# A change to a kernel

A Trainium2 kernel in raw Bass. Each change is traced through the code before it is run; then its result is given, and at the end why.

## The inputs

From the reference program:

~~~python
kernel_name = 'mk_decoder_postln_d1_seqx_r4_37e981'
~~~

The reference program's inputs, by name, type and shape:

~~~text
x: float32 [16, 128, 256]
ctx_512: float32 [16, 128, 128]
itok_BxS2xS_0_7: int32 [16, 128, 128]
L0_attn_W_q: float32 [512, 256]
L0_attn_W_k: float32 [512, 256]
L0_attn_W_v: float32 [256, 256]
L0_attn_W_alpha_w: float32 [512, 256]
L0_attn_W_alpha_b: float32 [512]
L0_attn_W_o: float32 [256, 256]
L0_xattn_proj_in: float32 [8, 512, 256]
L0_xattn_proj_out: float32 [8, 256, 512]
L0_ffn_w1_w: float32 [1024, 256]
L0_ffn_w1_s: float32 [1024]
L0_ffn_w2_w: float32 [1024, 256]
L0_ffn_w2_s: float32 [1024]
L0_ffn_h1_w: float32 [1024, 1024]
L0_ffn_h1_s: float32 [1024]
L0_ffn_h2_w: float32 [1024, 1024]
L0_ffn_h2_s: float32 [1024]
L0_ffn_w3_w: float32 [256, 1024]
L0_ffn_w3_s: float32 [256]
~~~

## The kernel

This version passes the check below. Parts that the changes do not touch are left out, as marked.

~~~python
import math
from contextlib import ExitStack
import numpy as np
import concourse.bass as bass
from concourse import mybir
F32 = mybir.dt.float32
F32R = mybir.dt.float32r
I32 = mybir.dt.int32
ALU = mybir.AluOpType
ACT = mybir.ActivationFunctionType
AX_X = mybir.AxisListType.X
RMAX = bass.bass_isa.ReduceOp.max
P = 128
B, S, D = 16, 128, 256
H, DH = 8, 64
HD = H * DH
E, DX = 8, 512
F = 1024
DC, XC, FC = D // P, DX // P, F // P
J = 4
G = B // J
N = J * S
WP = 3 * HD + D
WX = DC * DX + XC * D
WF = 2 * DC * F + 2 * FC * F + FC * D
PIECE = 512
LN_EPS = 1e-5
EPS = 1e-8
SCALE = 1.0 / math.sqrt(DH)
LOWEST = -3.0e38
IDLE = 12
VANISH = EPS * 2.0 ** -26
PIECES = WF // PIECE
assert S == P and B * H == P and WF % PIECE == 0 and PIECES == 2 * (2 * 8 + 6)
def decoder_kernel(nc, x, xT, wproj, wo, wv_rows, wo_rows, alpha_b, ctx, itok, wx, wffn, ffn_s, w3_s, out):
    with ExitStack() as stack:
        base = [16512]
        def region(nbytes):
            at = base[0]
            base[0] += nbytes
            return at
        def at(name, offset, shape, dt=F32):
            return nc.alloc_sbuf_tensor_at(name, [P, *shape], dt, offset=offset)
        def at_r(name, offset, shape):
            return at(name, offset, shape, F32R)
        def both(name, offset, shape):
            return at(name + "_r", offset, shape, F32R), at(name + "_f", offset, shape)
        def sem(name):
            return stack.enter_context(nc.semaphore(name))
        o_x, o_xh, o_xl = region(B * D * 4), region(B * D * 4), region(B * D * 4)
        o_w, o_ha, o_hb = region(WF * 4), region(2 * FC * N * 4), region(2 * FC * N * 4)
        x_tok = at("x_tok", o_x, [B, D])
        xT_hi = at_r("xT_hi", o_xh, [DC, B * S])
        xT_lo = at_r("xT_lo", o_xl, [DC, B * S])
        def small(name, shape, dt=F32):
            return at(name, region(-(-4 * math.prod(shape) // 32) * 32), shape, dt)
        gates, ident, scales, neq = small("gates", [B, E]), small("ident", [P]), small("scales", [4, FC]), small("neq", [PIECES])
        expert_no = small("expert_no", [E])
        bn, mv, var_eps = small("bn", [J, 6]), small("mv", [J, 2]), small("var_eps", [J])
        rstd, neghalf, rstd_again = small("rstd", [J]), small("neghalf", [J]), small("rstd_again", [J])
        extremes, extreme, products = small("extremes", [3]), small("extreme", [3]), small("products", [2])
        wide_col, wide_all = small("wide_col", [1]), small("wide_all", [1])
        c_tok = small("c_tok", [B])
        flag, wide_flag = small("flag", [1], I32), small("wide_flag", [1], I32)
        stage = small("stage", [2, PIECE])
        assert base[0] <= 229344
        xs_hi = at_r("xs_hi", o_xh, [B, DC, S])
        xs_lo, x0T = both("xs_lo", o_xl, [B, DC, S])
        wp_hi = at_r("wp_hi", o_w, [DC, WP])
        wp_lo, wp_raw = both("wp_lo", o_w + 14336, [DC, WP])
        wo_hi = at_r("wo_hi", o_w + 28672, [DC, D])
        wo_lo, wo_raw = both("wo_lo", o_w + 30720, [DC, D])
# ... lines 73 to 88 left out
        v_rows = at("v_rows", o_w + 32768, [B, D])
        r_now, v_now, n_now, raw_now, mx_now, sg_now, w_row = (
            at(n, o_w + 49152 + 1024 * i, [D]) for i, n in enumerate(
                ["r_now", "v_now", "n_now", "raw_now", "mx_now", "sg_now", "w_row"]))
        r_heads = at("r_heads", o_w + 57344, [H, D])
        w_scratch = at("w_scratch", o_ha, [B, D])
        wx_hi = at_r("wx_hi", o_hb, [2, WX])
        wx_lo, wx_raw = both("wx_lo", o_hb + 2 * WX * 4, [2, WX])
        hx_hi = at_r("hx_hi", o_ha, [2, XC, N])
        hx_lo = at_r("hx_lo", o_ha + 2 * XC * N * 4, [2, XC, N])
        wf_hi, wf_raw = both("wf_hi", o_w, [WF])
        xf_hi, xf_wide = both("xf_hi", o_xh, [DC, N])
        xf_lo = at_r("xf_lo", o_xh + 4096, [DC, N])
        s3_b = at("s3_b", o_xh + 8192, [D])
# ... lines 103 to 110 left out
        bank = [stack.enter_context(nc.psum_tensor(f"bank{i}", [P, 512], F32)) for i in range(8)]
        v_dram = nc.dram_tensor("v_dram", (B, S, D), F32, kind="Internal").ap()
        r_dram = nc.dram_tensor("r_dram", (P, S, D), F32, kind="Internal").ap()
# ... lines 114 to 185 left out
        s_xTlo_ok = sem("xTlo_ok")
        s_up_mm = sem("up_mm")
        s_relu_ok = sem("relu_ok")
        s_hlo_ok = sem("hlo_ok")
        s_down_mm = sem("down_mm")
        s_gated_ok = sem("gated_ok")
        s_wxhi_ok = sem("wxhi_ok")
        s_wxlo_ok = sem("wxlo_ok")
        s_stage_used = sem("stage_used")
        s_st_cmp = sem("st_cmp")
        s_wide_c = sem("wide_c")
        s_wide_a = sem("wide_a")
        s_wide_f = sem("wide_f")
# ... lines 199 to 201 left out
        s_f_ve = sem("f_ve")
        s_f_rstd = sem("f_rstd")
# ... lines 204 to 228 left out
        def groups(eng, body, *more):
            with eng.Fori(0, G - 1) as g:
                body(g, False, *more)
            body(G - 1, True, *more)
        def groups_behind(eng, body):
            body(0, True, False)
            with eng.Fori(1, G - 1) as g:
                body(g, False, False)
            body(G - 1, False, True)
        def steps(eng, step):
            with eng.Fori(0, G - 1) as g:
                step(g, True)
            step(G - 1, False)
        def pairs_of_experts(eng, body):
            with eng.Fori(1, E // 2 - 1) as p:
                body(p, False)
            body(E // 2 - 1, True)
        IN, OUT = slice(0, DC * DX), slice(DC * DX, WX)
        COLS = {"q": (0, HD), "k": (HD, HD), "a": (2 * HD, HD), "v": (3 * HD, D)}
        UBANK = [bank[i] for i in (1, 2, 6, 7)]
        def row_products_dma(sp_, rows, done):
            with sp_.Fori(0, D) as i:
                sp_.wait_ge(s_fall_row, done + i + 1)
                sp_.dma_start(w_row[:, :], rows[bass.ds(i, 1), :].rearrange("o d -> (o d)").partition_broadcast(P)
                              ).then_inc(s_fall_rowin, 16)
# ... lines 254 to 272 left out
        def row_products(dve, dst, src, done):
            dve.sem_inc(s_fall_row, 1)
            with dve.Fori(0, D) as i:
                dve.wait_ge(s_fall_rowin, (done + i) * 16 + 16)
                for b in range(B):
                    last = dve.scalar_tensor_tensor(out=w_scratch[:, b], in0=src[:, b], scalar=1.0, in1=w_row[:, :], op0=ALU.mult, op1=ALU.mult,
                                                    accum_out=dst[:, b, bass.ds(i, 1)])
                last.then_inc(s_fall_row, 1)
            dve.wait_ge(s_fall_row, done // D * (D + 1) + D + 1)
# ... lines 282 to 330 left out
            def load_first(e):
                for i, part in enumerate((IN, OUT)):
                    sp_.dma_start(wx_raw[:, e, part], wx[e, :, part]).then_inc(wx_in[e][i], 16)
# ... lines 334 to 359 left out
            def load_expert(e, expert, units):
                sp_.wait_ge(s_up_mm, units * XC)
                sp_.dma_start(wx_raw[:, e, IN], wx[bass.ds(expert, 1), :, IN].rearrange("e p w -> p (e w)")).then_inc(wx_in[e][0], 16)
                sp_.wait_ge(s_down_mm, (units + 2) * J)
                sp_.dma_start(wx_raw[:, e, OUT], wx[bass.ds(expert, 1), :, OUT].rearrange("e p w -> p (e w)")).then_inc(wx_in[e][1], 16)
            load_expert(0, 2, 7)
            def pair(p, last):
                for u in range(8):
                    if not last or u < 6:
                        for i in range(2):
                            n = ((p - 1) * 8 + u) * 2 + i
                            sp_.wait_ge(s_stage_used, n + 1)
                            sp_.dma_start(stage[:, i], wffn[:, bass.ds(n * PIECE, PIECE)]).then_inc(stage_in[i], 16)
                    if u == 0:
                        load_expert(1, p * 2 + 1, p * 8)
                    if u == 4 and not last:
                        load_expert(0, p * 2 + 2, p * 8 + 4)
# ... lines 377 to 394 left out
        def _(pool):
# ... lines 396 to 403 left out
            def low_half(t):
                pool.wait_ge(s_xs_hi_ok, t + 1)
                tile = lambda x_: x_[:, bass.ds(t, 1)].rearrange("p o c s -> p (o c) s")
                pool.tensor_tensor(tile(xs_lo), tile(x0T), tile(xs_hi).bitcast(F32), ALU.subtract).then_inc(s_xs_lo_ok, 1)
            def low_v(n, g, c):
                pool.wait_ge(s_vhi_ok, n + 1)
                cols = bass.ds(g * N, N)
                pool.tensor_tensor(vT_lo[:, c, cols], vp[:, c], vT_hi[:, c, cols].bitcast(F32), ALU.subtract).then_inc(s_vlo_ok, 1)
            for j in range(J):
                low_half(j)
            def project(g, first, last):
                for j in range(J):
# ... lines 416 to 430 left out
                    elif not first and not last:
                        quarter = (g - 1) * 2 + j // 3
                        pool.wait_ge(s_wxhi_ok, quarter + 1)
                        a = bass.ds(quarter * (WX // 4), WX // 4)
                        pool.tensor_tensor(wx_lo[:, 0, a], wx_raw[:, 0, a], wx_hi[:, 0, a].bitcast(F32), ALU.subtract).then_inc(s_wxlo_ok, 1)
            groups_behind(pool, project)
            def expert_low(e, n):
                for c in range(4):
                    pool.wait_ge(s_wxhi_ok, n * 4 + c + 1)
                    a = slice(c * WX // 4, (c + 1) * WX // 4)
                    pool.tensor_tensor(wx_lo[:, e, a], wx_raw[:, e, a], wx_hi[:, e, a].bitcast(F32), ALU.subtract).then_inc(s_wxlo_ok, 1)
            def root(g):
                pool.wait_ge(s_ve_ok, g)
                pool.tensor_tensor(rstd[:, :], var_eps[:, :], neghalf[:, :], ALU.pow).then_inc(s_rstd_ok, 1)
            pool.wait_ge(s_ve_first, 1)
            pool.tensor_tensor(rstd[:, :], var_eps[:, :], neghalf[:, :], ALU.pow).then_inc(s_rstd_ok, 1)
            pool.wait_ge(s_again, 1)
            pool.tensor_tensor(rstd_again[:, :], var_eps[:, :], neghalf[:, :], ALU.pow).then_inc(s_again_ok, 1)
            pool.wait_ge(s_xn_ok, J)
            expert_low(1, 1)
            def step(g, front):
                if front:
                    root(g + 1)
            steps(pool, step)
            expert_low(0, 2)
            def pair(p, last):
                expert_low(1, p * 2 + 1)
                if not last:
                    expert_low(0, p * 2 + 2)
            pairs_of_experts(pool, pair)
            def ln_rstd(sem_in, sem_out, n, a=slice(0, J)):
                pool.wait_ge(sem_in, n)
                pool.tensor_tensor(rstd[:, a], var_eps[:, a], neghalf[:, a], ALU.pow).then_inc(sem_out, 1)
            ln_rstd(s_f_ve, s_f_rstd, 1)
            pool.wait_ge(s_wide_c, 1)
            pool.partition_all_reduce(wide_all[:, :], wide_col[:, :], P, RMAX).then_inc(s_wide_a, 1)
            pool.wait_ge(s_wide_f, 1)
            wide = pool.value_load(wide_flag[0:1, 0:1], min_val=0, max_val=1)
            def ffn(g, last, exact):
                if not last:
                    ln_rstd(s_f_ve, s_f_rstd, g + 2)
                for part in range(3 if last else 1):
                    ln_rstd(s_e_ve, s_e_rstd, g + 1 + part, (slice(0, 2), slice(2, 3), slice(3, 4))[part] if last else slice(0, J))
# ... lines 474 to 480 left out
        def _(act):
# ... lines 482 to 486 left out
            def high_half(t):
                tile = lambda x_: x_[:, bass.ds(t, 1)].rearrange("p o c s -> p (o c) s")
                act.activation(tile(xs_hi), tile(x0T), ACT.Copy).then_inc(s_xs_hi_ok, 1)
            def high_v(n, g, c):
                act.wait_ge(s_v_out, n + 3)
                act.activation(vT_hi[:, c, bass.ds(g * N, N)], vp[:, c], ACT.Copy).then_inc(s_vhi_ok, 1)
                act.wait_ge(s_vsize_ok, n + 2)
                act.activation(v_size[:, :], vp[:, c], ACT.Abs, accum_out=v_sizes[:, bass.ds(n, 1)]).then_inc(s_vsize_ok, 1)
            for n, name in enumerate("aqkv"):
                c0, cn = COLS[name]
                act.wait_ge(wp_in[n], 16)
                act.activation(wp_hi[:, :, c0:c0 + cn], wp_raw[:, :, c0:c0 + cn], ACT.Copy).then_inc(s_wp_hi_ok, 1)
                if n == 0:
                    act.wait_ge(s_x0T_in, 16)
                    for j in range(J):
                        high_half(j)
            def absolute(t, r):
                act.wait_ge(s_al_out, t + 3)
                act.wait_ge(s_sp_ok, t + 1)
                act.activation(sp[:, r], al[:, r], ACT.Abs).then_inc(s_abs_ok, 1)
            def exponential(t, r):
                act.wait_ge(s_abs_ok, t + 1)
                act.activation(sp[:, r], sp[:, r], ACT.Exp, scale=-1.0).then_inc(s_exp_ok, 1)
            def logarithm(t, r):
                act.wait_ge(s_exp_ok, t + 1)
                act.activation(sp[:, r], sp[:, r], ACT.Ln, bias=1.0).then_inc(s_ln_ok, 1)
            def project(g, first, last):
                for j in range(J):
# ... lines 515 to 543 left out
                    elif not first and not last:
                        for part in wx_in[0]:
                            act.wait_ge(part, 16)
                        a = bass.ds(((g - 1) * 2 + j // 3) * (WX // 4), WX // 4)
                        act.activation(wx_hi[:, 0, a], wx_raw[:, 0, a], ACT.Copy).then_inc(s_wxhi_ok, 1)
                    if j == 0 and last:
                        act.wait_ge(s_wo_in, 16)
                        act.activation(wo_hi[:, :, :], wo_raw[:, :, :], ACT.Copy).then_inc(s_wo_hi_ok, 1)
            groups_behind(act, project)
            def expert_high(e, n, parts=range(4)):
                for c in parts:
                    if c % 2 == 0:
                        act.wait_ge(wx_in[e][c // 2], (n - e) * 8 + 16)
                    a = slice(c * WX // 4, (c + 1) * WX // 4)
                    act.activation(wx_hi[:, e, a], wx_raw[:, e, a], ACT.Copy).then_inc(s_wxhi_ok, 1)
            for t in range(J):
                act.wait_ge(s_u_mm, t + 1)
                act.activation(u_sb[:, t], UBANK[t % 4][:, 0:D], ACT.Copy).then_inc(s_u_out, 1)
            act.wait_ge(s_tab_d, 2)
            act.activation(decT[:, :], decT[:, :], ACT.Exp).then_inc(s_tab_exp, 1)
            act.activation(betT[:, :], betT[:, :], ACT.Exp).then_inc(s_tab_exp, 1)
            for t in range(J, B):
                act.wait_ge(s_u_mm, t + 1)
                act.activation(u_sb[:, t], UBANK[t % 4][:, 0:D], ACT.Copy).then_inc(s_u_out, 1)
            expert_high(1, 1)
            def halves_x(g):
                for j in range(J):
                    act.wait_ge(s_xT_mm, g * J + j + 1)
                    act.activation(xT_hi[:, :, bass.ds((g * J + j) * S, S)], bank[4 + j][:, 0:D].rearrange("p (c s) -> p c s", c=DC),
                                   ACT.Copy).then_inc(s_xThi_ok, 1)
            def relu(unit, place, c, b):
                act.wait_ge(s_up_mm, unit * XC + c + 1)
                act.wait_ge(s_down_mm, (unit + 1) * J)
                act.activation(hx_hi[:, place, c], bank[b][:, :], ACT.Relu).then_inc(s_relu_ok, 1)
            def step(g, front):
                for c in range(XC):
                    relu(g * 2 + 1, 1, c, c % 2)
                    if c == 1:
                        if front:
                            halves_x(g + 1)
                        else:
                            expert_high(0, 2, (0, 1))
                for c in range(XC):
                    relu(g * 2 + 2, 0, c, c % 2)
                    if c == 1 and not front:
                        expert_high(0, 2, (2, 3))
            halves_x(0)
            for c in range(XC):
                relu(0, 0, c, 4 + c)
            steps(act, step)
            def keep(n0):
                for j in range(J):
                    act.wait_ge(s_f_xn, n0 + j + 1)
                    act.activation(x_tok[:, bass.ds(n0 + j, 1)].rearrange("p o d -> p (o d)"), xn2[:, j], ACT.Copy).then_inc(s_f_keep, 1)
            def norm2_T(n0, exact, done=s_f_xhi):
                for j in range(J):
                    act.wait_ge(s_f_T, n0 + j + 1)
                    src = bank[4 + j][:, 0:D].rearrange("p (c s) -> p c s", c=DC)
                    dst = (xf_hi if exact else xf_wide)[:, :, j * S:j * S + S]
                    act.activation(dst, src, ACT.Copy).then_inc(done, 1)
            def pair(p, last):
                for u in range(8):
                    if u < 7 or not last:
                        for c in range(XC):
                            relu(p * 8 + u + 1, (u + 1) % 2, c, c % 2)
                    if u == 1:
                        expert_high(1, p * 2 + 1)
                    if u == 5 and not last:
                        expert_high(0, p * 2 + 2)
                    if u == 7 and last:
                        keep(0)
                        norm2_T(0, True)
            pairs_of_experts(act, pair)
            act.wait_ge(s_wide_f, 1)
            wide = act.value_load(wide_flag[0:1, 0:1], min_val=0, max_val=1)
            def high(count, m):
                act.wait_ge(s_f_hf, count + 1 + 4)
                act.activation(ha_hi[:, m], hf[:, m % 3], ACT.Copy).then_inc(s_f_hi, 1)
            def ffn(g, last, exact):
                for n in range(3 * FC):
                    layer, m = divmod(n, FC)
                    if exact and n == FC:
                        high(g * FC + FC - 1, FC - 1)
                    act.wait_ge(s_f_mm, (g * 3 * FC + n) + 1)
                    if layer == 0:
                        act.wait_ge(s_f_hf, g * FC + m + 3)
                        act.activation(silu[:, m % 2], bank[2 * (m % 4)][:, :], ACT.Silu, scale=scales[:, 0, m:m + 1]).then_inc(s_f_silu, 1)
                        if exact and m > 0:
                            high(g * FC + m - 1, m - 1)
                    else:
                        b = bank[m % 4]
                        if exact:
                            scale = scales[:, 1 + layer, m:m + 1]
                            act.activation([hb_hi, ha_hi][layer - 1][:, m], b[:, :], ACT.Gelu, scale=scale).then_inc(s_f_hi, 1)
                            act.wait_ge(s_f_lo, g * 3 * FC + n + 1)
                            act.activation(hf[:, n % 3], b[:, :], ACT.Gelu, scale=scale).then_inc(s_l_out, 1)
                        else:
                            dst = [hb_wide, ha_wide][layer - 1]
                            act.activation(dst[:, m], b[:, :], ACT.Gelu, scale=scales[:, 1 + layer, m:m + 1]).then_inc(s_l_out, 1)
                    if n == 2 * FC - 1 and not last:
                        keep((g + 1) * J)
                        norm2_T((g + 1) * J, exact)
# ... lines 646 to 654 left out
        def _(pe):
            def product(dst, pairs, inc=None):
                for n, (a, b) in enumerate(pairs):
                    mm = pe.matmul(dst, a, b, start=(n == 0), stop=(n == len(pairs) - 1))
                if inc is not None:
                    mm.then_inc(inc, 1)
                return mm
            def three(a_hi, a_lo, b_hi, b_lo):
                return [(a_hi, b_hi), (a_hi, b_lo), (a_lo, b_hi)]
            def values(g):
                pe.wait_ge(s_wp_lo_ok, 4)
                pe.wait_ge(s_xs_lo_ok, g * J + J)
                for o in range(DC):
                    pe.wait_ge(s_v_out, g * DC + o + 1)
                    a = slice(3 * HD + o * P, 3 * HD + o * P + P)
                    rows = slice(g * J, g * J + J)
                    product(bank[6 + o][:, :].rearrange("p (j s) -> p j s", j=J), [pair for c in range(DC) for pair in three(
                        wp_hi[:, c, a], wp_lo[:, c, a], xs_hi[:, rows, c], xs_lo[:, rows, c])], s_v_mm)
            def project(t, n):
                r = t % 2
                c0, cn = COLS["aqk"[n]]
                pe.wait_ge(s_xs_lo_ok, t + 1)
                pe.wait_ge(s_wp_lo_ok, n + 1)
                pe.wait_ge((s_al_out, s_q_out, s_k_out)[n], t + 1)
                product(bank[r * 3 + n][:, :], [pair for c in range(DC) for pair in three(
                    xs_hi[:, t, c], xs_lo[:, t, c], wp_hi[:, c, c0:c0 + cn], wp_lo[:, c, c0:c0 + cn])],
                    (s_a_mm, s_q_mm, s_k_mm)[n])
# ... lines 682 to 689 left out
            def output(t):
                pe.wait_ge(s_u_out, t + 1)
                pe.wait_ge(s_vlo_ok, t // J * DC + DC + 2)
                a = slice(t * S, t * S + S)
                product(UBANK[t % 4][:, 0:D], [pair for c in range(DC) for pair in three(
                    vT_hi[:, c, a], vT_lo[:, c, a], wo_hi[:, c], wo_lo[:, c])], s_u_mm)
# ... lines 696 to 712 left out
            for i in range(3):
                mm = pe.transpose(bank[3][0:1, (i + 1) * P:(i + 1) * P + P], extremes[:, i:i + 1], ident[:, :])
            mm.then_inc(s_extremes_T, 1)
            for t in range(2 * J + 2, 4 * J):
                output(t)
# ... lines 718 to 721 left out
            def turned(g):
                for j in range(J):
                    pe.wait_ge(s_xn_ok, g * J + j + 1)
                    pe.transpose(bank[4 + j][:, 0:P], x_tok[:, g * J + j, 0:P], ident[:, :])
                    pe.transpose(bank[4 + j][:, P:2 * P], x_tok[:, g * J + j, P:2 * P], ident[:, :]).then_inc(s_xT_mm, 1)
            def up(unit, e, g, c, expert, b):
                if c == 0:
                    pe.wait_ge(s_xTlo_ok, g * J + J)
                    pe.wait_ge(s_wxlo_ok, expert * 4 + 2)
                wi_hi = wx_hi[:, e, IN].rearrange("p (c d) -> p c d", c=DC)
                wi_lo = wx_lo[:, e, IN].rearrange("p (c d) -> p c d", c=DC)
                if b < 2:
                    pe.wait_ge(s_hlo_ok, unit * XC + c + 1)
                a, cols = slice(c * P, c * P + P), (slice(g * N, g * N + N) if isinstance(g, int) else bass.ds(g * N, N))
                product(bank[b][:, :], [pair for i in range(DC) for pair in three(
                    wi_hi[:, i, a], wi_lo[:, i, a], xT_hi[:, i, cols], xT_lo[:, i, cols])], s_up_mm)
            def down(unit, place, e, j, expert):
                wo_h = wx_hi[:, e, OUT].rearrange("p (c d) -> p c d", c=XC)
                wo_l = wx_lo[:, e, OUT].rearrange("p (c d) -> p c d", c=XC)
                if j == 0:
                    pe.wait_ge(s_wxlo_ok, expert * 4 + 4)
                pe.wait_ge(s_gated_ok, unit * J + j + 1)
                a = slice(j * S, j * S + S)
                for c in range(XC):
                    if j == 0:
                        pe.wait_ge(s_hlo_ok, unit * XC + c + 1 + 2)
                    for i, (x_, w_) in enumerate(three(hx_hi[:, place, c, a], hx_lo[:, place, c, a], wo_h[:, c], wo_l[:, c])):
                        mm = pe.matmul(bank[2 + j % 2][:, 0:D], x_, w_, start=(c == 0 and i == 0), stop=(c == XC - 1 and i == 2))
                mm.then_inc(s_down_mm, 1)
            pe.sem_inc(s_down_mm, 2 * J)
            turned(0)
            for c in range(XC):
                up(0, 0, 0, c, 0, 4 + c)
            for n in range(2 * G):
                for c in range(XC):
# ... lines 757 to 760 left out
                    down(n, n % 2, n % 2, c, n % 2)
            def norm2_T(n0):
                for j in range(J):
                    pe.wait_ge(s_f_xn, n0 + j + 1)
                    pe.transpose(bank[4 + j][:, 0:P], xn2[:, j, 0:P], ident[:, :])
                    pe.transpose(bank[4 + j][:, P:2 * P], xn2[:, j, P:2 * P], ident[:, :]).then_inc(s_f_T, 1)
            def pair(p, last):
                for u in range(8):
                    for c in range(XC):
                        if u == 7 and last and c == 2:
                            norm2_T(0)
                        if u < 7:
                            up(p * 8 + u + 1, (u + 1) // G, (u + 1) % G, c, p * 2 + (u + 1) // G, c % 2)
                        elif not last:
                            up(p * 8 + 8, 0, 0, c, p * 2 + 2, c % 2)
                        down(p * 8 + u, u % 2, u // G, c, p * 2 + u // G)
# ... lines 777 to 780 left out
            def ffn(g, last, exact):
                wf = wf_hi if exact else wf_raw
                x_parts = [xf_hi, xf_lo] if exact else [xf_wide]
                a_parts = [ha_hi, ha_lo] if exact else [ha_wide]
                b_parts = [hb_hi, hb_lo] if exact else [hb_wide]
                pe.wait_ge(s_f_xlo if exact else s_f_xhi, g * J + J)
                for m in range(FC):
                    r = 2 * (m % 4)
                    if m == 1:
                        pe.wait_ge(s_gated_ok, B * E + 2)
                    if m == 2:
                        pe.wait_ge(s_e_mul, g * J + 1)
                    for o, b in ((W1, r), (W2, r + 1)):
                        pe.wait_ge(s_f_hf, g * FC + m + 1)
                        mm = product(bank[b][:, :], [(wf[:, o + c * F + m * P:o + c * F + m * P + P], part[:, c])
                                                     for c in range(DC) for part in x_parts])
                    mm.then_inc(s_f_mm, 1)
                for layer, (o, parts) in enumerate(((H1, a_parts), (H2, b_parts))):
                    for m in range(FC):
                        n = (layer + 1) * FC + m
                        if m < 4:
                            pe.wait_ge(s_f_hf, g * FC + FC - 2 + 4) if layer == 0 else pe.wait_ge(s_l_out, (g * 2 + layer) * FC - 4 + m + 1)
                        else:
                            pe.wait_ge(s_l_out, (g * 2 + layer) * FC + m - 4 + 1)
                        for k in range(FC):
                            if m == 0:
                                if exact:
                                    pe.wait_ge(s_f_lo, g * 3 * FC + layer * FC + k + 4)
                                elif layer == 0:
                                    pe.wait_ge(s_f_hf, g * FC + k + 1 + 4)
                                else:
                                    pe.wait_ge(s_l_out, g * 2 * FC + k + 1)
                            for i, part in enumerate(parts):
                                mm = pe.matmul(bank[m % 4][:, :], wf[:, o + k * F + m * P:o + k * F + m * P + P], part[:, k],
                                               start=(k == 0 and i == 0), stop=(k == FC - 1 and i == len(parts) - 1))
                        mm.then_inc(s_f_mm, 1)
                    if layer == 0 and not last:
                        norm2_T((g + 1) * J)
                if not last:
                    pe.wait_ge(s_f_xlo if exact else s_f_xhi, (g + 2) * J)
                for pair in ((0, 1), (2,), (3,)) if last else ((0, 1), (2, 3)):
                    for k in range(FC):
                        if pair[0] == 0:
                            pe.wait_ge(s_f_lo, g * 3 * FC + 2 * FC + k + 4) if exact else pe.wait_ge(s_l_out, g * 2 * FC + FC + k + 1)
                        for j in pair:
                            a = slice(j * S, j * S + S)
                            for i, part in enumerate(a_parts):
                                mm = pe.matmul(bank[4 + j][:, 0:D], part[:, k, a], wf[:, W3 + k * D:W3 + k * D + D],
                                               start=(k == 0 and i == 0), stop=(k == FC - 1 and i == len(a_parts) - 1))
                            if k == FC - 1:
                                mm.then_inc(s_e_y, 1)
            with pe.If(wide < 1):
                groups(pe, ffn, True)
# ... lines 834 to 840 left out
        def _(dve):
# ... lines 842 to 853 left out
            def gate(b, e, scratch):
                dve.scalar_tensor_tensor(
                    out=scratch, in0=itok_sb[:, bass.ds(b, 1)].rearrange("p b k -> p (b k)"), scalar=expert_no[:, bass.ds(e, 1)],
                    in1=ctx_sb[:, bass.ds(b, 1)].rearrange("p b k -> p (b k)"), op0=ALU.is_equal, op1=ALU.mult,
                    accum_out=gates[:, bass.ds(b, 1), bass.ds(e, 1)].rearrange("p b e -> p (b e)"))
            def a_sum(t, r):
                dve.wait_ge(s_ln_ok, t + 1)
                dve.scalar_tensor_tensor(out=sp[:, r], in0=al[:, r], scalar=0.0, in1=sp[:, r], op0=ALU.max,
                                         op1=ALU.add).then_inc(s_sp_sum, 1)
                dve.wait_ge(s_sp_sum, t + 1)
                dve.tensor_reduce(a_tok[:, bass.ds(t, 1)].rearrange("p o h -> p (o h)"), sp[:, r].rearrange("p (h d) -> p h d", h=H),
                                  AX_X, ALU.add).then_inc(s_sp_ok, 1)
            def b_sum(t, r):
                dve.wait_ge(s_qk_ok, t + 3)
                dve.tensor_reduce(b_tok[:, bass.ds(t, 1)].rearrange("p o h -> p (o h)"), qk[:, r].rearrange("p (h d) -> p h d", h=H),
                                  AX_X, ALU.add).then_inc(s_b_red, 1)
            def take_v(n, c):
                dve.wait_ge(s_v_mm, n + 1)
                dve.wait_ge(s_v_out, n + 2)
                dve.tensor_scalar(sgn[:, :], bank[6 + c][:, :], 0.0, 2 * EPS, ALU.is_ge, ALU.mult).then_inc(s_sgn_ok, 1)
                dve.wait_ge(s_sgn_ok, n + 1)
                dve.wait_ge(s_vlo_ok, n + 1)
                dve.wait_ge(s_vsize_ok, n + 1)
                dve.scalar_tensor_tensor(out=vp[:, c], in0=sgn[:, :], scalar=EPS, in1=bank[6 + c][:, :],
                                         op0=ALU.subtract, op1=ALU.add).then_inc(s_v_out, 1)
# ... lines 879 to 911 left out
            def group_row(g, j):
                return x_tok[:, bass.ds(g * J + j, 1)].rearrange("p o d -> p (o d)")
            def norm_means(n0, stats, means, var):
                for j in range(J):
                    dve.wait_ge(stats, n0 + j + 1)
                    dve.sem_inc(s_bn_tick, 1)
                    dve.bn_aggr(mv[:, j], bn[:, j]).then_inc(means, 1)
                dve.wait_ge(means, n0 + J)
                dve.tensor_scalar(var_eps[:, :], mv[:, :, 1], LN_EPS, None, ALU.add).then_inc(var, 1)
            def residual(g, j, added, stats):
                row_sum(g, j, added)
                row_stats(g, j, added, stats)
            def row_sum(g, j, added):
                t = g * J + j
                dve.wait_ge(s_u_out, t + 1 + 4)
                dve.scalar_tensor_tensor(out=group_row(g, j), in0=u_sb[:, bass.ds(t, 1)].rearrange("p o d -> p (o d)"),
                                         scalar=c_tok[:, bass.ds(t, 1)], in1=group_row(g, j), op0=ALU.mult, op1=ALU.add).then_inc(added, 1)
            def row_stats(g, j, added, stats):
                t = g * J + j
                dve.wait_ge(added, t + 1)
                dve.sem_inc(s_bn_tick, 1)
                dve.bn_stats(bn[:, j], group_row(g, j)).then_inc(stats, 1)
            chain = [0]
            def link(instruction):
                instruction.then_inc(s_chain, 1)
                chain[0] += 1
                dve.wait_ge(s_chain, chain[0])
# ... lines 939 to 959 left out
            dve.wait_ge(s_vsize_ok, G * DC + 2)
            dve.tensor_reduce(extremes[:, 1:2], v_sizes[:, :], AX_X, ALU.max).then_inc(s_extremes_ok, 1)
            dve.wait_ge(s_B_T, 1)
            dve.tensor_reduce(c_tok[:, :], bank[0][:, P:2 * P].rearrange("p (b h) -> p b h", h=H), AX_X, ALU.add).then_inc(s_c_ok, 1)
            dve.wait_ge(s_c_ok, 1)
            dve.wait_ge(s_xtok_in, 16)
# ... lines 966 to 976 left out
            link(dve.tensor_scalar(products[0:1, 1:2], extreme[0:1, 2:3], VANISH, None, ALU.mult))
            dve.tensor_tensor(flag[0:1, :], products[0:1, 0:1], products[0:1, 1:2], ALU.is_gt).then_inc(s_flag_ok, 1)
            dve.wait_ge(s_flag_ok, 1)
            stepwise = dve.value_load(flag[0:1, 0:1], min_val=0, max_val=1)
            def rest():
                dve.sem_inc(s_hlo_ok, 2)
                dve.sem_inc(s_gated_ok, 2)
                dve.sem_inc(s_stage_used, 2)
                dve.sem_inc(s_f_hf, 4)
                dve.sem_inc(s_f_lo, 3)
                dve.sem_inc(s_e_mul, 1)
                def norm_apply(row, dst, g, root, normed):
                    dve.wait_ge(root, g + 1)
                    for j in range(J):
                        dve.tensor_scalar(dst(j), row(j), mv[:, j, 0:1], rstd[:, j:j + 1], ALU.subtract, ALU.mult).then_inc(normed, 1)
                def halves_x(g):
                    for j in range(J):
                        dve.wait_ge(s_xThi_ok, g * J + j + 1)
                        cols = bass.ds((g * J + j) * S, S)
                        dve.tensor_tensor(xT_lo[:, :, cols], bank[4 + j][:, 0:D].rearrange("p (c s) -> p c s", c=DC),
                                          xT_hi[:, :, cols].bitcast(F32), ALU.subtract).then_inc(s_xTlo_ok, 1)
                def low(unit, place, c, b):
                    dve.wait_ge(s_relu_ok, unit * XC + c + 1)
                    dve.scalar_tensor_tensor(out=hx_lo[:, place, c], in0=bank[b][:, :], scalar=0.0, in1=hx_hi[:, place, c].bitcast(F32),
                                             op0=ALU.max, op1=ALU.subtract).then_inc(s_hlo_ok, 1)
                def gated(unit, g, j, expert):
                    dve.wait_ge(s_down_mm, unit * J + j + 1 + 2 * J)
                    dve.wait_ge(s_gated_ok, unit * J + j + 1)
                    gate = gates[:, bass.ds(g * J + j, 1), bass.ds(expert, 1)].rearrange("p b e -> p (b e)")
                    dve.scalar_tensor_tensor(out=group_row(g, j), in0=bank[2 + j % 2][:, 0:D], scalar=gate, in1=group_row(g, j),
                                             op0=ALU.mult, op1=ALU.add).then_inc(s_gated_ok, 1)
                def rows_added(g, c):
                    residual(g, c, s_res_ok, s_bn_ok)
                    if c == XC - 1:
                        norm_means(g * J, s_bn_ok, s_mv_ok, s_ve_ok)
                def step(g, front, further):
                    for c in range(XC):
                        low(g * 2 + 1, 1, c, c % 2)
                        if c == 0 and front:
                            norm_apply(lambda j: group_row(g + 1, j), lambda j: group_row(g + 1, j), g + 1, s_rstd_ok, s_xn_ok)
                        if c == 2 and front:
                            halves_x(g + 1)
                        gated(g * 2, g, c, 0)
                        for e in range(2, 4):
                            gate(g * J + c, e, masked_late[:, c * 2 + e - 2])
                    for c in range(XC):
                        low(g * 2 + 2, 0, c, c % 2)
                        if further:
                            rows_added(g + 2, c)
                        gated(g * 2 + 1, g, c, 1)
                        if front:
                            for e in range(2):
                                gate((g + 1) * J + c, e, masked_late[:, c * 2 + e])
# ... lines 1030 to 1040 left out
                def take_piece(p, u, i):
                    n = ((p - 1) * 8 + u) * 2 + i
                    dve.wait_ge(stage_in[i], (n - i) * 8 + 16)
                    dve.tensor_copy(wf_hi[:, bass.ds(n * PIECE, PIECE)], stage[:, i]).then_inc(s_st_cmp, 1)
                    dve.wait_ge(s_st_cmp, n + 1)
                    dve.scalar_tensor_tensor(out=stage[:, i], in0=stage[:, i], scalar=1.0, in1=wf_hi[:, bass.ds(n * PIECE, PIECE)].bitcast(F32),
                                             op0=ALU.mult, op1=ALU.not_equal, accum_out=neq[:, bass.ds(n, 1)]).then_inc(s_stage_used, 1)
                def norm2_stats(n0):
                    for j in range(J):
                        dve.bn_stats(bn[:, j], x_tok[:, bass.ds(n0 + j, 1)].rearrange("p o d -> p (o d)")).then_inc(s_f_bn, 1)
                    norm_means(n0, s_f_bn, s_f_mv, s_f_ve)
                def norm2_apply(n0, g):
                    norm_apply(lambda j: x_tok[:, bass.ds(n0 + j, 1)].rearrange("p o d -> p (o d)"), lambda j: xn2[:, j], g, s_f_rstd, s_f_xn)
                def norm2_low(n0):
                    for j in range(J):
                        dve.wait_ge(s_f_xhi, n0 + j + 1)
                        src = bank[4 + j][:, 0:D].rearrange("p (c s) -> p c s", c=DC)
                        cols = slice(j * S, j * S + S)
                        dve.tensor_tensor(xf_lo[:, :, cols], src, xf_hi[:, :, cols].bitcast(F32), ALU.subtract).then_inc(s_f_xlo, 1)
                def pair(p, last):
                    for u in range(8):
                        for c in range(XC):
                            if u < 7 or not last:
                                low(p * 8 + u + 1, (u + 1) % 2, c, c % 2)
                            if u == 7 and c == 3 and last:
                                norm2_low(0)
                            gated(p * 8 + u, u % G, c, p * 2 + u // G)
                            if c < 2 and (not last or u < 6):
                                take_piece(p, u, c)
                            if not last:
                                gate(u * 2 + c // 2, p * 2 + 2 + c % 2, masked_late[:, c])
                        if u == 5 and last:
                            dve.wait_ge(s_stage_used, PIECES + 2)
                            dve.tensor_reduce(wide_col[:, :], neq[:, :], AX_X, ALU.max).then_inc(s_wide_c, 1)
                            norm2_stats(0)
                        if u == 6 and last:
                            norm2_apply(0, 0)
                            dve.wait_ge(s_wide_a, 1)
                            dve.tensor_scalar(wide_flag[:, :], wide_all[:, :], 0.0, None, ALU.is_gt).then_inc(s_wide_f, 1)
                pairs_of_experts(dve, pair)
                dve.wait_ge(s_gated_ok, B * E + 2)
                dve.wait_ge(s_wide_f, 1)
                wide = dve.value_load(wide_flag[0:1, 0:1], min_val=0, max_val=1)
                dve.wait_ge(s_s3_in, 16)
                dve.wait_ge(s_small_in, 16)
                def low_part(g, n):
                    layer, m = divmod(n, FC)
                    dve.wait_ge(s_f_hi, g * 3 * FC + n + 1)
                    dst, hi = [(ha_lo, ha_hi), (hb_lo, hb_hi), (ha_lo, ha_hi)][layer]
                    dve.tensor_tensor(dst[:, m], hf[:, n % 3], hi[:, m].bitcast(F32), ALU.subtract).then_inc(s_f_lo, 1)
                def ffn(g, last, exact):
# ... lines 1092 to 1114 left out
                    def summed(j):
                        t = g * J + j
                        dve.wait_ge(s_e_y, t + 1)
                        dve.tensor_tensor(y_s[:, j % 2], bank[4 + j][:, 0:D], s3_b[:, :], ALU.mult).then_inc(s_e_mul, 1)
                        dve.wait_ge(s_e_mul, t + 2)
                        row = x_tok[:, bass.ds(t, 1)].rearrange("p o d -> p (o d)")
                        dve.tensor_tensor(row, y_s[:, j % 2], row, ALU.add).then_inc(s_e_add, 1)
                        dve.wait_ge(s_e_add, t + 1)
                        dve.sem_inc(s_bn_tick, 1)
                        dve.bn_stats(bn[:, j], row).then_inc(s_e_bn, 1)
                    def means(part):
                        for j in part:
                            dve.wait_ge(s_e_bn, g * J + j + 1)
                            dve.sem_inc(s_bn_tick, 1)
                            dve.bn_aggr(mv[:, j], bn[:, j]).then_inc(s_e_mv, 1)
                        dve.wait_ge(s_e_mv, g * J + part[-1] + 1)
                        a = slice(part[0], part[-1] + 1)
                        dve.tensor_scalar(var_eps[:, a], mv[:, a, 1], LN_EPS, None, ALU.add).then_inc(s_e_ve, 1)
                    def scaled(part, n):
                        dve.wait_ge(s_e_rstd, n)
                        for j in part:
                            dve.tensor_scalar(group_row(g, j), group_row(g, j), mv[:, j, 0:1], rstd[:, j:j + 1], ALU.subtract, ALU.mult).then_inc(s_e_xo, 1)
# ... lines 1137 to 1172 left out
def tiled(w, chunks):
    return np.ascontiguousarray(np.asarray(w).T.reshape(chunks, P, -1).transpose(1, 0, 2))
# ... lines 1175 to 1193 left out
def kernel(**inputs):
    import concourse.bacc as bacc
    from concourse.bass_utils import run_bass_kernel_spmd
    nc = bacc.Bacc("TRN2", target_bir_lowering=False, num_devices=1)
    arrays, args = {}, []
    for name, array in laid_out(inputs).items():
        arrays[f"in_{name}"] = array
        args.append(nc.dram_tensor(f"in_{name}", array.shape, mybir.dt.from_np(array.dtype), kind="ExternalInput").ap())
    args.append(nc.dram_tensor("out_0", (B, S, D), F32, kind="ExternalOutput").ap())
    decoder_kernel(nc, *args)
    return run_bass_kernel_spmd(nc, [arrays], core_ids=[0]).results[0]["out_0"]
~~~

## The check

Each version is built for the chip and then run in the instruction-level simulator with its race detector on. The run must end, and the outputs must be finite and agree with the reference within bounds. A version can fail by a data race, a semaphore race, a deadlock, NaN or inf, wrong values, a read of memory that it has not written, or a refusal by the build. The simulator fills memory that was never written with NaN and refuses most reads of bytes that still belong to an earlier tile.

## Change 1, to the kernel above

~~~diff
--- before.py
+++ after.py
@@ -58,11 +58,13 @@
         expert_no = small("expert_no", [E])
         bn, mv, var_eps = small("bn", [J, 6]), small("mv", [J, 2]), small("var_eps", [J])
         rstd, neghalf, rstd_again = small("rstd", [J]), small("neghalf", [J]), small("rstd_again", [J])
-        extremes, extreme, products = small("extremes", [3]), small("extreme", [3]), small("products", [2])
+        extreme_all = small("extremes", [8])
+        extremes, extreme, products = extreme_all[:, 0:3], extreme_all[:, 3:6], extreme_all[:, 6:8]
         wide_col, wide_all = small("wide_col", [1]), small("wide_all", [1])
         c_tok = small("c_tok", [B])
         flag, wide_flag = small("flag", [1], I32), small("wide_flag", [1], I32)
         stage = small("stage", [2, PIECE])
+        right = small("right", [2, D])
         assert base[0] <= 229344
         xs_hi = at_r("xs_hi", o_xh, [B, DC, S])
         xs_lo, x0T = both("xs_lo", o_xl, [B, DC, S])
@@ -92,8 +94,9 @@
                 ["r_now", "v_now", "n_now", "raw_now", "mx_now", "sg_now", "w_row"]))
         r_heads = at("r_heads", o_w + 57344, [H, D])
         w_scratch = at("w_scratch", o_ha, [B, D])
-        wx_hi = at_r("wx_hi", o_hb, [2, WX])
-        wx_lo, wx_raw = both("wx_lo", o_hb + 2 * WX * 4, [2, WX])
+        wx_both = at_r("wx_both", o_hb, [2, 2, WX])
+        wx_hi, wx_lo = wx_both[:, 0], wx_both[:, 1]
+        wx_raw = at("wx_raw", o_hb + 2 * WX * 4, [2, WX])
         hx_hi = at_r("hx_hi", o_ha, [2, XC, N])
         hx_lo = at_r("hx_lo", o_ha + 2 * XC * N * 4, [2, XC, N])
         wf_hi, wf_raw = both("wf_hi", o_w, [WF])
@@ -189,6 +192,8 @@
         s_hlo_ok = sem("hlo_ok")
         s_down_mm = sem("down_mm")
         s_gated_ok = sem("gated_ok")
+        s_right_ok = sem("right_ok")
+        s_row_ok = sem("row_ok")
         s_wxhi_ok = sem("wxhi_ok")
         s_wxlo_ok = sem("wxlo_ok")
         s_stage_used = sem("stage_used")
@@ -434,8 +439,15 @@
                         a = bass.ds(quarter * (WX // 4), WX // 4)
                         pool.tensor_tensor(wx_lo[:, 0, a], wx_raw[:, 0, a], wx_hi[:, 0, a].bitcast(F32), ALU.subtract).then_inc(s_wxlo_ok, 1)
             groups_behind(pool, project)
-            def expert_low(e, n):
-                for c in range(4):
+            def ln_rstd(sem_in, sem_out, n, a=slice(0, J)):
+                pool.wait_ge(sem_in, n)
+                pool.tensor_tensor(rstd[:, a], var_eps[:, a], neghalf[:, a], ALU.pow).then_inc(sem_out, 1)
+            def right_added(unit, g, j):
+                pool.wait_ge(s_right_ok, unit * J + j + 3)
+                row = x_tok[:, g * J + j]
+                pool.tensor_tensor(row, right[:, j % 2], row, ALU.add).then_inc(s_row_ok, 1)
+            def expert_low(e, n, parts=range(4)):
+                for c in parts:
                     pool.wait_ge(s_wxhi_ok, n * 4 + c + 1)
                     a = slice(c * WX // 4, (c + 1) * WX // 4)
                     pool.tensor_tensor(wx_lo[:, e, a], wx_raw[:, e, a], wx_hi[:, e, a].bitcast(F32), ALU.subtract).then_inc(s_wxlo_ok, 1)
@@ -448,22 +460,35 @@
             pool.tensor_tensor(rstd_again[:, :], var_eps[:, :], neghalf[:, :], ALU.pow).then_inc(s_again_ok, 1)
             pool.wait_ge(s_xn_ok, J)
             expert_low(1, 1)
-            def step(g, front):
-                if front:
-                    root(g + 1)
-            steps(pool, step)
-            expert_low(0, 2)
+            def step(g, further, last):
+                for j in range(J):
+                    right_added(g * 2, g, j)
+                    if last and j == 1:
+                        expert_low(0, 2, (0, 1))
+                for j in range(J):
+                    if further and j == J - 1:
+                        root(g + 2)
+                    right_added(g * 2 + 1, g, j)
+                    if last and j == 1:
+                        expert_low(0, 2, (2, 3))
+            root(1)
+            for g in range(G - 1):
+                step(g, g < G - 2, False)
+            step(G - 1, False, True)
             def pair(p, last):
-                expert_low(1, p * 2 + 1)
-                if not last:
-                    expert_low(0, p * 2 + 2)
-            pairs_of_experts(pool, pair)
-            def ln_rstd(sem_in, sem_out, n, a=slice(0, J)):
-                pool.wait_ge(sem_in, n)
-                pool.tensor_tensor(rstd[:, a], var_eps[:, a], neghalf[:, a], ALU.pow).then_inc(sem_out, 1)
-            ln_rstd(s_f_ve, s_f_rstd, 1)
-            pool.wait_ge(s_wide_c, 1)
-            pool.partition_all_reduce(wide_all[:, :], wide_col[:, :], P, RMAX).then_inc(s_wide_a, 1)
+                for u in range(8):
+                    for j in range(J):
+                        right_added(p * 8 + u, u % G, j)
+                        if u == 2:
+                            expert_low(1, p * 2 + 1, (j,))
+                        if u == 6 and not last:
+                            expert_low(0, p * 2 + 2, (j,))
+                    if u == 5 and last:
+                        ln_rstd(s_f_ve, s_f_rstd, 1)
+                        pool.wait_ge(s_wide_c, 1)
+                        pool.partition_all_reduce(wide_all[:, :], wide_col[:, :], P, RMAX).then_inc(s_wide_a, 1)
+            for p in range(1, E // 2):
+                pair(p, p == E // 2 - 1)
             pool.wait_ge(s_wide_f, 1)
             wide = pool.value_load(wide_flag[0:1, 0:1], min_val=0, max_val=1)
             def ffn(g, last, exact):
@@ -575,9 +600,15 @@
                 act.wait_ge(s_up_mm, unit * XC + c + 1)
                 act.wait_ge(s_down_mm, (unit + 1) * J)
                 act.activation(hx_hi[:, place, c], bank[b][:, :], ACT.Relu).then_inc(s_relu_ok, 1)
+            def right_half(unit, g, j, expert):
+                act.wait_ge(s_gated_ok, unit * J + j + 3)
+                act.wait_ge(s_row_ok, unit * J + j + 3)
+                gate = gates[:, bass.ds(g * J + j, 1), bass.ds(expert, 1)].rearrange("p b e -> p (b e)")
+                act.activation(right[:, j % 2], bank[2 + j % 2][:, D:2 * D], ACT.Copy, scale=gate).then_inc(s_right_ok, 1)
             def step(g, front):
                 for c in range(XC):
                     relu(g * 2 + 1, 1, c, c % 2)
+                    right_half(g * 2, g, c, 0)
                     if c == 1:
                         if front:
                             halves_x(g + 1)
@@ -585,11 +616,13 @@
                             expert_high(0, 2, (0, 1))
                 for c in range(XC):
                     relu(g * 2 + 2, 0, c, c % 2)
+                    right_half(g * 2 + 1, g, c, 1)
                     if c == 1 and not front:
                         expert_high(0, 2, (2, 3))
             halves_x(0)
             for c in range(XC):
                 relu(0, 0, c, 4 + c)
+            act.sem_inc(s_right_ok, 2)
             steps(act, step)
             def keep(n0):
                 for j in range(J):
@@ -603,9 +636,10 @@
                     act.activation(dst, src, ACT.Copy).then_inc(done, 1)
             def pair(p, last):
                 for u in range(8):
-                    if u < 7 or not last:
-                        for c in range(XC):
+                    for c in range(XC):
+                        if u < 7 or not last:
                             relu(p * 8 + u + 1, (u + 1) % 2, c, c % 2)
+                        right_half(p * 8 + u, u % G, c, p * 2 + u // G)
                     if u == 1:
                         expert_high(1, p * 2 + 1)
                     if u == 5 and not last:
@@ -737,16 +771,21 @@
                     wi_hi[:, i, a], wi_lo[:, i, a], xT_hi[:, i, cols], xT_lo[:, i, cols])], s_up_mm)
             def down(unit, place, e, j, expert):
                 wo_h = wx_hi[:, e, OUT].rearrange("p (c d) -> p c d", c=XC)
-                wo_l = wx_lo[:, e, OUT].rearrange("p (c d) -> p c d", c=XC)
+                wo_hl = wx_both[:, :, e, OUT].rearrange("p h (c d) -> p h c d", c=XC)
                 if j == 0:
                     pe.wait_ge(s_wxlo_ok, expert * 4 + 4)
                 pe.wait_ge(s_gated_ok, unit * J + j + 1)
+                pe.wait_ge(s_right_ok, unit * J + j + 1)
                 a = slice(j * S, j * S + S)
                 for c in range(XC):
                     if j == 0:
                         pe.wait_ge(s_hlo_ok, unit * XC + c + 1 + 2)
-                    for i, (x_, w_) in enumerate(three(hx_hi[:, place, c, a], hx_lo[:, place, c, a], wo_h[:, c], wo_l[:, c])):
-                        mm = pe.matmul(bank[2 + j % 2][:, 0:D], x_, w_, start=(c == 0 and i == 0), stop=(c == XC - 1 and i == 2))
+                    if c > 0:
+                        pe.matmul(bank[2 + j % 2][:, 0:D], hx_lo[:, place, c, a], wo_h[:, c], start=False, stop=False)
+                    mm = pe.matmul(bank[2 + j % 2][:, :].rearrange("p (h d) -> p h d", h=2), hx_hi[:, place, c, a], wo_hl[:, :, c],
+                                   start=(c == 0), stop=(c == XC - 1))
+                    if c == 0:
+                        pe.matmul(bank[2 + j % 2][:, 0:D], hx_lo[:, place, c, a], wo_h[:, c], start=False, stop=False)
                 mm.then_inc(s_down_mm, 1)
             pe.sem_inc(s_down_mm, 2 * J)
             turned(0)
@@ -788,6 +827,7 @@
                     r = 2 * (m % 4)
                     if m == 1:
                         pe.wait_ge(s_gated_ok, B * E + 2)
+                        pe.wait_ge(s_right_ok, B * E + 2)
                     if m == 2:
                         pe.wait_ge(s_e_mul, g * J + 1)
                     for o, b in ((W1, r), (W2, r + 1)):
@@ -981,6 +1021,7 @@
             def rest():
                 dve.sem_inc(s_hlo_ok, 2)
                 dve.sem_inc(s_gated_ok, 2)
+                dve.sem_inc(s_row_ok, 4)
                 dve.sem_inc(s_stage_used, 2)
                 dve.sem_inc(s_f_hf, 4)
                 dve.sem_inc(s_f_lo, 3)
@@ -1002,6 +1043,7 @@
                 def gated(unit, g, j, expert):
                     dve.wait_ge(s_down_mm, unit * J + j + 1 + 2 * J)
                     dve.wait_ge(s_gated_ok, unit * J + j + 1)
+                    dve.wait_ge(s_row_ok, unit * J + j + 1)
                     gate = gates[:, bass.ds(g * J + j, 1), bass.ds(expert, 1)].rearrange("p b e -> p (b e)")
                     dve.scalar_tensor_tensor(out=group_row(g, j), in0=bank[2 + j % 2][:, 0:D], scalar=gate, in1=group_row(g, j),
                                              op0=ALU.mult, op1=ALU.add).then_inc(s_gated_ok, 1)
@@ -1072,6 +1114,7 @@
                         if u == 5 and last:
                             dve.wait_ge(s_stage_used, PIECES + 2)
                             dve.tensor_reduce(wide_col[:, :], neq[:, :], AX_X, ALU.max).then_inc(s_wide_c, 1)
+                            dve.wait_ge(s_row_ok, 4 + (p * 8 + 5) * J)
                             norm2_stats(0)
                         if u == 6 and last:
                             norm2_apply(0, 0)
@@ -1079,6 +1122,7 @@
                             dve.tensor_scalar(wide_flag[:, :], wide_all[:, :], 0.0, None, ALU.is_gt).then_inc(s_wide_f, 1)
                 pairs_of_experts(dve, pair)
                 dve.wait_ge(s_gated_ok, B * E + 2)
+                dve.wait_ge(s_row_ok, B * E + 4)
                 dve.wait_ge(s_wide_f, 1)
                 wide = dve.value_load(wide_flag[0:1, 0:1], min_val=0, max_val=1)
                 dve.wait_ge(s_s3_in, 16)
~~~

### Trace

1. The diff, hunk by hunk.
 - Small tiles: `extremes`, `extreme`, `products` become slices of one 8-word tile; `right` [2, D] is new.
 - `wx_hi`, `wx_lo` become slices of `wx_both` [2, 2, WX]; `wx_raw` keeps its offset.
 - New semaphores `s_right_ok`, `s_row_ok`.
 - Pool: `right_added`, split `expert_low`, `root` moved, loops unrolled in Python, `ln_rstd` and the all-reduce moved into `pair` at u = 5.
 - Act: `right_half` after each `relu` slot of `step` and `pair`; `sem_inc(s_right_ok, 2)`.
 - PE: `down` writes all 512 columns of bank 2 or 3; a wait on `s_right_ok` there and in `ffn`.
 - DVE: `sem_inc(s_row_ok, 4)`, a wait in `gated`, one before `norm2_stats(0)`, one after the pairs.

2. Space. 16512 + 3·16384 = 65664; WF·4 = 90112 gives 155776; two regions of 32768 give 221312. Small tiles: 512 + 512 + 128 + 192 + 32 + 96 + 32 + 32 + 96 (three roots) + 32 (extremes) + 64 + 64 + 64 + 4096 + 2048 = 8000. The total is 229312, against `assert base[0] <= 229344`. It fits by 32 bytes, and the packing of `extremes` is what makes it fit.

3. `wx_both` layout. WX = 2048. The h = 0 half spans o_hb to o_hb + 2·WX·4; the h = 1 half starts at o_hb + 2·WX·4, the same address as `wx_raw`. The addresses equal the old ones, so the subtract in `expert_low` still overwrites the raw words in place.

4. The wide matmul. `wo_hl[:, :, c]` is [P, 2, 256], h stepping 4096 elements along the partition; the output is [P, 2, 256], 512 fp32 words, one bank. The Trainium skill's PSUM page allows one bank per matmul output, and says a matmul without `first_mm` adds where the written bit is set. At c = 0 the wide one has `start=True` and writes both halves; the narrow lo product then adds to the left. For c = 1..3 the narrow one precedes the wide one, and the last `mm` is the wide one at c = 3, which carries `then_inc(s_down_mm, 1)`. Left holds hi·hi + lo·hi, right holds hi·lo: the same three products as before.

5. Do Act and DVE collide in bank 2 or 3? With n = unit·J + j, `s_gated_ok` starts at 2. `right_half` waits `s_gated_ok >= n + 3`, meaning n + 1 completed gated rows, so gated(n) is done before Act reads the bank. PE's `down(n)` waits `s_right_ok >= n + 1` from a start of 2, so right_half(n − 2) has finished with that bank. The same-bank users are serialized.

6. The `right` slots and rows. right_half(n) waits `s_row_ok >= n + 3` from a start of 4, so right_added(n − 2) has left slot j % 2. right_added(n) waits `s_right_ok >= n + 3`, so right_half(n) has written it. gated(n) waits `s_row_ok >= n + 1`, so right_added(n − 4) is done; in the first phase units 2g and 2g + 1 share rows exactly 4 apart. For n = 0, 4 >= 1 holds; a middle case n = 4 needs 5, right_added(0). In the pairs, the same row is 16 apart. The slots and rows are ordered.

7. Initial increments. `act.sem_inc(s_right_ok, 2)` precedes every right_half on Act; `dve.sem_inc(s_row_ok, 4)` precedes every gated, and Pool's first increment follows gated(0) through Act. No wait can be met by a different mix.

8. Pool's `root`. root(1) precedes step 0, satisfying `norm_apply` of step 0, which waits `s_rstd_ok >= 2`. root(g + 2) at j = 3 waits for the `norm_means` that DVE issues at c = 3 in `rows_added(g + 2, c)`, before gated(2g + 1, 3). Roots 1, 2, 3 all occur, and Pool has not yet asked for right_added(2g + 1, 3), so no cycle arises here.

9. Act's first step. Order: relu(1, 0), right_half(0), relu(1, 1), right_half(1), then `halves_x(1)`. right_half(1) needs gated(1), which DVE issues at c = 1, ahead of its own `halves_x` at c = 2. PE's lines around `turned` in this loop are left out; nothing printed closes a cycle.

10. Last pair, p = 3, u = 5. DVE waits `s_row_ok >= 4 + 29·4 = 120`, that is units 0 to 28. Group 0 was last added in unit 28, so `norm2_stats(0)` reads finished rows. Pool has done unit 29's adds before `ln_rstd` and the all-reduce; DVE supplies `s_wide_c` and `s_f_ve` without needing unit 30's adds. That closes.

11. Last pair, u = 7, unit 31, where Act has no relu left. Act's new loop is `for c in range(XC):` with `right_half(p * 8 + u, u % G, c, p * 2 + u // G)`, and only after the four trips comes `if u == 7 and last:` with `keep(0)` and `norm2_T(0, True)`. Before the change Act skipped the loop at this u and went straight to `keep` and `norm2_T`.
 Act's waits: for c = 3, n = 31·4 + 3 = 127, so `act.wait_ge(s_gated_ok, 130)`.
 DVE at u = 7: for c = 3 it runs `if u == 7 and c == 3 and last: norm2_low(0)` first, and only then `gated(p * 8 + u, u % G, c, ...)`.
 `norm2_low(0)` begins with `dve.wait_ge(s_f_xhi, n0 + j + 1)`, here `s_f_xhi >= 1`.

12. Can either wait be met from elsewhere? `s_f_xhi` is raised, in the printed lines, by Act's `norm2_T(n0, exact, done=s_f_xhi)`; its first call is the one behind right_half(127). The printed initial increments in `rest` do not include `s_f_xhi`, and a pre-increment would defeat its use as a per-tile readiness count. `s_gated_ok` at that moment is 2 + 127 = 129, since gated(0) to gated(126) are done and gated(127) sits behind `norm2_low`. 129 < 130. Act waits for DVE's gated(127); DVE waits for Act's `norm2_T(0, True)`. Each wait lies in program order before the instruction that would release the other.

13. Does the jam depend on timing? PE may have completed `norm2_T(0)` (c == 2) and down(31, 3), yet neither raises those two semaphores. Pool is held at right_added(127), which needs `s_right_ok >= 130`. The cycle has no timing in it, on any schedule.

14. Remaining places. In `right_half`, `scale=gate` is a [P, 1] pointer; the Trainium skill's ScalarE page lists scale as an immediate or per-partition pointer, and gates are written on DVE before gated(n). `right_added` uses SBUF only, legal for Pool. The post-loop waits `B * E + 4` and `B * E + 2` match 128 rows, but are never reached.

15. Weighing. Space, banks, slots and rows hold up. The two-engine cycle of steps 11 and 12 is certain whenever the `rest` path reaches the last unit, and nothing before it fails in the printed lines. The forecast is that the run stops with Act waiting on `s_gated_ok` and DVE on `s_f_xhi`.

Verdict before the run: it deadlocks (chance of passing: 4 in 100).

### Result

The version deadlocked.

~~~text
DeadlockException: Deadlock detected!
simulate(): machine quiescent with 10 timeline(s) still parked — deadlock:
  Core 0: ACT waits for DVE, DVE waits for ACT.
  The program has branches, so an instruction said to be still to come may never run.
  Core 0: ACT is stuck at I-2506 (EventSemaphore, just before kernel.py:607): gated_ok (Sem177) is 129 and must be >= 130. DVE I-9958 (TensorScalarPtr, kernel.py:1048) would add 1, but comes 5 instructions after I-9948, where DVE is stuck; 89 more instructions would add to it.
  Core 0: DVE is stuck at I-9948 (TensorTensor, kernel.py:1101): f_xhi (Sem195) is 0 and must be >= 1. ACT I-2517 (Activation, kernel.py:636) would add 1, but comes 6 instructions after I-2506, where ACT is stuck; 11 more instructions would add to it.
  Core 0: PL is stuck at I-1074 (TensorTensor, kernel.py:448): right_ok (Sem178) is 129 and must be >= 130. ACT I-2507 (Activation, kernel.py:607) would add 1, but comes 1 instruction after I-2506, where ACT is stuck.
  Core 0: SP is stuck at I-14090 (FusedRegOps, just before kernel.py:393): e_xo (Sem211) is 0 and must be >= 1. DVE I-10322 (TensorScalarPtr, kernel.py:1180) would add 1, but comes 155 instructions 
~~~

## Trying a fix

Steps 11 and 12 found this: `gated_ok` 129 of 130 stops ACT, `f_xhi` 0 of 1 stops DVE. Act can issue `norm2_T(0, True)` before `right_half` at c = 3.

~~~diff
--- before.py
+++ after.py
@@ -640,4 +640,7 @@
                         if u < 7 or not last:
                             relu(p * 8 + u + 1, (u + 1) % 2, c, c % 2)
+                        if u == 7 and c == 3 and last:
+                            keep(0)
+                            norm2_T(0, True)
                         right_half(p * 8 + u, u % G, c, p * 2 + u // G)
                     if u == 1:
@@ -645,7 +648,4 @@
                     if u == 5 and not last:
                         expert_high(0, p * 2 + 2)
-                    if u == 7 and last:
-                        keep(0)
-                        norm2_T(0, True)
             pairs_of_experts(act, pair)
             act.wait_ge(s_wide_f, 1)
~~~

`right_half(126)` needs only `gated(126)`, which precedes `norm2_low(0)`. `keep(0)` then needs normalized rows from u = 6, and PE issues its transposes before down(31, 2). So `s_f_xhi` reaches 4, `gated(127)` runs and the last `right_half` follows. No count or space changes. The remaining risk is a race in the feed-forward part, which this deadlock hid; that outweighs any risk in the moved calls. Chance of passing: 85 in 100.

The patched version passed the check.

The pass confirms that with `keep(0)` and `norm2_T(0, True)` ahead of the last `right_half` the cycle is gone and no second fault shows; the patched version was not run on a chip. The patch cures the fault and keeps the whole change; it gives up nothing, since `right_half(127)` needs `gated(127)`, which stands behind `norm2_low(0)` in any case. The forecast's "needs only `gated(126)`" is false: `right_half(126)` also waits for `s_row_ok` >= 129, met by `right_added(124)`.

## Why change 1 failed

The rule comes from the code: each engine runs its stream in program order, so two engines deadlock when each one's wait stands before the instruction that would release the other. Before the change Act had no `right_half`: in the last unit it went straight to `keep(0)` and `norm2_T(0, True)`, and so did not depend on DVE's last `gated`. A chip would hang too (not run).

The trace in hindsight. Steps 11 and 12 decided it, and step 13's account of Pool held as well. The failing run settled step 12's one inference, that no unprinted line had raised `s_f_xhi` in advance. Step 9 left the omitted PE lines open; the failing run passed that loop and stalled in the last unit. The patched version then ran to the end, through the waits after the loop that step 14 called never reached, and showed no second fault.

To carry over. When a wait on another engine is added to an engine's stream, check at each place where it lands, the first and last trips of a loop included, whether the awaited increment needs, directly or through a third engine, an instruction that stands later on the waiting engine.
